# A change to a kernel

A Trainium2 kernel in Tile for eight cores. Each change is traced through the code before it is run; then its result is given, and at the end why.

## The inputs

From the reference program:

~~~python
kernel_name = 'mk_hybrid_d1_jaxref_r4_33d7ad'
~~~

The reference program's inputs, by name, type and shape, before any split over the cores:

~~~text
L0_attn_a_x: bfloat16 [8, 1024, 256]
L0_attn_a_wq: bfloat16 [256, 256]
L0_attn_a_bq: bfloat16 [256]
L0_attn_a_wk: bfloat16 [256, 256]
L0_attn_a_bk: bfloat16 [256]
L0_attn_a_wv: bfloat16 [256, 256]
L0_attn_a_bv: bfloat16 [256]
L0_attn_a_wo: bfloat16 [256, 256]
L0_attn_a_bo: bfloat16 [256]
L0_attn_a_w3d: bfloat16 [3, 256]
L0_attn_a_b3d: bfloat16 [3]
L0_attn_b_Wkqv: bfloat16 [16, 256, 48]
L0_attn_b_bkqv: bfloat16 [16, 48]
L0_ffn_W_r: bfloat16 [256, 256]
L0_ffn_W_k: bfloat16 [256, 256]
L0_ffn_W_v: bfloat16 [256, 256]
L0_ffn_mu_r: bfloat16 [256]
L0_ffn_mu_k: bfloat16 [256]
~~~

## The kernel

This version passes the check below.

~~~python
import concourse.bass as bass
import concourse.tile as tile
from concourse import mybir
F = mybir.ActivationFunctionType
A = mybir.AluOpType
AX = mybir.AxisListType
f32 = mybir.dt.float32
bf = mybir.dt.bfloat16
GROUPS = [list(range(8))]
EPS = 1e-5
LIMIT = 60.0
def input_shard_spec():
    return {"L0_attn_a_x": (("core_a", "core_b", "hbm"), None, None)}
class K:
    def __init__(self, tc, ins, outs):
        self.tc, self.nc, self.ins, self.outs = tc, tc.nc, ins, outs
    def dep(self, later, earlier, why="order"):
        self.tc.add_manual_dep(
            later.ins, earlier.ins.name,
            mybir.DependencyInfo(mybir.DependencyClass.NoSync, mybir.DependencyReason.DATA),
            reason=why)
    def cp(self, eng, out, in_):
        return self.nc.scalar.copy(out, in_) if eng == "a" else self.nc.vector.tensor_copy(out, in_)
    def load(self):
        nc, c, ins = self.nc, self.c, self.ins
        nc.scalar.preload_act_table_set("sqrt_and_others")
        x = ins["L0_attn_a_x"].rearrange("o (t p) d -> p (o t) d", p=128)
        self.x1 = c.tile([128, 8, 256], bf, name="x1")
        for b in range(4):
            nc.sync.dma_start(out=self.x1[:, 2 * b:2 * b + 2, :], in_=x[:, 2 * b:2 * b + 2, :])
        self.w3 = c.tile([3, 256], bf, name="w3")
        nc.gpsimd.dma_start(out=self.w3[:], in_=ins["L0_attn_a_w3d"][:, :])
        self.nat, self.cols = {}, {}
        def nat(n, key, eng):
            t = c.tile([128, 2, 256], bf, name="nat_" + n)
            eng.dma_start(out=t[:], in_=ins[key].rearrange("(c p) d -> p c d", p=128))
            self.nat[n] = t
        def col(n, key, eng):
            t = c.tile([128, 2], bf, name="col_" + n)
            eng.dma_start(out=t[:], in_=ins[key].rearrange("(c p) -> p c", p=128))
            self.cols[n] = t
        nat("wo", "L0_attn_a_wo", nc.scalar)
        nat("wv", "L0_attn_a_wv", nc.scalar)
        nat("wk", "L0_ffn_W_k", nc.scalar)
        nat("wr", "L0_ffn_W_r", nc.sync)
        nat("wz", "L0_ffn_W_v", nc.sync)
        col("muk", "L0_ffn_mu_k", nc.sync)
        col("mur", "L0_ffn_mu_r", nc.sync)
        col("bv", "L0_attn_a_bv", nc.sync)
        self.bo = c.tile([1, 256], bf, name="bo")
        nc.sync.dma_start(out=self.bo[:], in_=ins["L0_attn_a_bo"].rearrange("(o d) -> o d", o=1))
        self.wq_nat = c.tile([128, 2, 16, 48], bf, name="wq_nat")
        wsrc = ins["L0_attn_b_Wkqv"].rearrange("h (c p) f -> p c h f", p=128)
        for cc in range(2):
            nc.sync.dma_start(out=self.wq_nat[:, cc], in_=wsrc[:, cc])
        self.bk = c.tile([1, 16, 48], bf, name="bk")
        nc.sync.dma_start(out=self.bk[:], in_=ins["L0_attn_b_bkqv"].rearrange("(o h) f -> o h f", o=1))
    def consts(self):
        nc, c = self.nc, self.c
        self.ones = c.tile([128, 512], bf, name="ones")
        nc.vector.memset(self.ones[:], 1.0)
        idt = c.tile([128, 128], bf, name="idt")
        nc.vector.memset(idt[:], 1.0)
        nc.gpsimd.affine_select(idt[:], idt[:], pattern=[[1, 128]], compare_op=A.is_equal, fill=0.0,
                                base=0, channel_multiplier=-1)
        self.idt = idt
        self.mhalf = c.tile([128, 8], f32, name="mhalf")
        nc.vector.memset(self.mhalf[:], -0.5)
        self.negm = c.tile([128, 128], bf, name="negm")
        nc.vector.memset(self.negm[:], -1.0 / 256)
        self.RQ = c.tile([128, 8, 18], bf, name="RQ")
        self.RK = c.tile([128, 8, 18], bf, name="RK")
        nc.vector.memset(self.RQ[:], 1.0)
        nc.vector.memset(self.RK[:], 1.0)
        self.Vp = c.tile([128, 8, 257], bf, name="Vp")
        nc.vector.memset(self.Vp[:, :, 256:257], 1.0)
        self.rs1 = c.tile([128, 8], f32, name="rs1")
    def consts_late(self):
        nc, c = self.nc, self.c
        self.e0 = c.tile([128, 128], bf, name="e0")
        nc.gpsimd.memset(self.e0[:], 0.0)
        nc.gpsimd.memset(self.e0[0:1, :], 1.0)
        self.xnT = []
        for l in range(2):
            t = c.tile([128, 2, 1026], bf, name=f"xnT_f{l}")
            nc.gpsimd.memset(t[:, :, 0:2], 0.0)
            self.xnT.append(t)
        self.V = c.tile([128, 8, 16, 17], bf, name="V")
        nc.gpsimd.memset(self.V[:, :, :, 16:17], 1.0)
    def transposed(self, name):
        nc = self.nc
        src = self.nat[name]
        p = self.pm.tile([128, 2, 256], bf, tag="m", name="wT_ps")
        for dc in range(2):
            for cc in range(2):
                nc.tensor.transpose(p[:, cc, dc * 128:dc * 128 + 128], src[:, dc, cc * 128:cc * 128 + 128], self.idt[:])
        return p
    def weights_a(self):
        nc, c = self.nc, self.c
        p = self.pm.tile([128, 2, 4], bf, tag="m", name="w3_ps")
        for cc in range(2):
            nc.tensor.transpose(p[:, cc, 0:3], self.w3[:, cc * 128:cc * 128 + 128], self.idt[0:3, 0:3])
        w3T = c.tile([128, 2, 3], bf, name="w3T")
        nc.vector.tensor_copy(w3T[:], p[:, :, 0:3])
        p = self.pm.tile([128, 2, 3], f32, tag="m", name="w3c_ps")
        for cc in range(2):
            nc.tensor.matmul(p[:, cc, :], lhsT=self.idt[:], rhs=w3T[:, cc, :], start=True, stop=False)
            for c2 in range(2):
                nc.tensor.matmul(p[:, cc, :], lhsT=self.negm[:], rhs=w3T[:, c2, :], start=False, stop=c2 == 1)
        self.w3T = c.tile([128, 2, 3], bf, name="w3c")
        nc.vector.tensor_copy(self.w3T[:], p[:])
    def weights_vo1(self):
        nc, c = self.nc, self.c
        p = self.transposed("wo")
        self.woT = c.tile([128, 2, 256], bf, name="woT")
        nc.scalar.copy(self.woT[:], p[:])
    def weights_vo2(self):
        nc, c = self.nc, self.c
        woT = self.woT
        self.vo_ps = p = self.pm.tile([128, 2, 256], f32, tag="m", name="wvo_ps")
        for cc in range(2):
            for ec in range(2):
                nc.tensor.matmul(p[:, cc, :], lhsT=self.nat["wv"][:, ec, cc * 128:cc * 128 + 128], rhs=woT[:, ec, :],
                                 start=ec == 0, stop=ec == 1)
        self.wvo = c.tile([128, 2, 256], bf, name="wvo")
        nc.scalar.copy(self.wvo[:], p[:])
    def weights_vo3(self):
        nc, c = self.nc, self.c
        woT = self.woT
        for cc in range(2):
            p = self.pm.tile([128, 256], f32, tag="m", name="wvm_ps")
            nc.tensor.matmul(p[:], lhsT=self.idt[:], rhs=self.wvo[:, cc, :], start=True, stop=False)
            for c2 in range(2):
                nc.tensor.matmul(p[:], lhsT=self.negm[:], rhs=self.wvo[:, c2, :], start=False, stop=c2 == 1)
            if cc == 0:
                self.wvc = c.tile([128, 2, 256], bf, name="wvc")
            nc.scalar.copy(self.wvc[:, cc, :], p[:])
        pb = self.pm.tile([128, 256], f32, tag="m", name="ba_ps")
        bvb = c.tile([128, 2, 128], bf, name="bvb")
        nc.gpsimd.tensor_copy(bvb[:], self.cols["bv"][:, :, None].broadcast_to([128, 2, 128]))
        for ec in range(2):
            nc.tensor.matmul(pb[:], lhsT=bvb[:, ec, :], rhs=woT[:, ec, :], start=ec == 0, stop=False)
        nc.tensor.matmul(pb[:], lhsT=self.ones[0:1, 0:128], rhs=self.bo[:], start=False, stop=True)
        ba = c.tile([128, 256], f32, name="ba")
        nc.scalar.copy(ba[:], pb[:])
        self.ba = ba
    def x1bias(self, t):
        self.nc.gpsimd.tensor_tensor(self.x1b[:, t, :], self.x1[:, t, :], self.ba[:], A.add)
    def weights_ffn1(self, k):
        nc, c = self.nc, self.c
        n, mu = (("wk", "muk"), ("wr", "mur"))[k]
        m32 = c.tile([128, 2, 2], f32, name="mu_" + n)
        nc.gpsimd.tensor_copy(m32[:, 0, :], self.cols[mu][:])
        nc.gpsimd.tensor_scalar(m32[:, 1, :], self.cols[mu][:], -1.0, 1.0, A.mult, A.add)
        p = self.transposed(n)
        w = c.tile([128, 2, 2, 256], bf, name="fw_" + n)
        for s in range(2):
            for cc in range(2):
                nc.scalar.activation(w[:, s, cc, :], p[:, cc, :], F.Copy, scale=m32[:, s, cc:cc + 1])
        self.fw[n] = w
    def weights_ffn2(self):
        nc, c = self.nc, self.c
        p = self.transposed("wz")
        w = c.tile([128, 2, 256], bf, name="fw_wz")
        nc.scalar.activation(w[:], p[:], F.Copy, scale=0.5)
        self.fw["wz"] = w
    def weights_qkv(self):
        nc, c = self.nc, self.c
        self.wv_ = c.tile([128, 3, 2, 256], bf, name="wkqv")
        for f in range(3):
            for cc in range(2):
                nc.gpsimd.tensor_copy(self.wv_[:, f, cc].rearrange("p (h f) -> p h f", f=16),
                                      self.wq_nat[:, cc, :, 16 * f:16 * f + 16])
        self.bV = c.tile([128, 256], bf, name="bV")
        nc.gpsimd.memset(self.bV[:], 0.0)
        nc.gpsimd.tensor_copy(self.bV[0:1].rearrange("p (h f) -> p h f", f=16), self.bk[:, :, 32:48])
        bq = c.tile([1, 256], bf, name="bq")
        nc.gpsimd.tensor_copy(bq[:].rearrange("p (h f) -> p h f", f=16), self.bk[:, :, 16:32])
        pb = self.pm.tile([128, 2], f32, tag="m", name="bq_ps")
        for g in range(2):
            nc.tensor.matmul(pb[:, g:g + 1], lhsT=bq[:, 128 * g:128 * g + 128], rhs=self.e0[0:1, 0:1], start=True, stop=True)
        self.bQ = c.tile([128, 2], f32, name="bQ")
        nc.vector.tensor_scalar(self.bQ[:], pb[:], 0.25, None, A.mult)
    def head_masks(self):
        nc, c = self.nc, self.c
        ind = c.tile([128, 8], bf, name="ind")
        nc.gpsimd.memset(ind[:], 1.0)
        nc.gpsimd.affine_select(ind[:], ind[:], pattern=[[-16, 8]], compare_op=A.is_ge, fill=0.0, base=0,
                                channel_multiplier=1)
        nc.gpsimd.affine_select(ind[:], ind[:], pattern=[[16, 8]], compare_op=A.is_ge, fill=0.0, base=15,
                                channel_multiplier=-1)
        self.ind = ind
        self.ind4 = c.tile([128, 4], bf, name="ind4")
        nc.gpsimd.tensor_tensor(self.ind4[:], ind[:, 0:4], ind[:, 4:8], A.add)
    def head_masks2(self):
        nc, c = self.nc, self.c
        self.hm4 = c.tile([128, 4, 256], bf, name="hm4")
        nc.vector.tensor_copy(self.hm4[:], self.ind4[:, :, None].broadcast_to([128, 4, 256]))
    def head_masks3(self):
        nc, c = self.nc, self.c
        self.hm = c.tile([128, 8, 256], bf, name="hm")
        self.dep(nc.gpsimd.tensor_copy(self.hm[:], self.ind[:, :, None].broadcast_to([128, 8, 256])), self.lastpow)
    def stats(self, x, nt, rs=None):
        nc, w = self.nc, self.w
        st = w.tile([128, 2, 6], f32, tag="st", name="st")
        mv = w.tile([128, 2, 2], f32, tag="mv", name="mv")
        if rs is None:
            rs = w.tile([128, 2], f32, tag="rs", name="rs")
        ve = w.tile([128, 2], f32, tag="ve", name="ve")
        for t in range(nt):
            nc.vector.bn_stats(st[:, t, :], x[t])
        for t in range(nt):
            nc.vector.bn_aggr(mv[:, t, :], st[:, t, :])
        nc.vector.tensor_scalar(ve[:, 0:nt], mv[:, 0:nt, 1], EPS, None, A.add)
        self.lastpow = nc.gpsimd.tensor_tensor(rs[:, 0:nt], ve[:, 0:nt], self.mhalf[:, 0:nt], A.pow)
        return mv, rs
    def rawT(self, b):
        nc = self.nc
        p = self.pm.tile([128, 2, 256], bf, tag="m", name="xT_ps")
        for t in range(2):
            for cc in range(2):
                nc.tensor.transpose(p[:, cc, t * 128:t * 128 + 128], self.x1[:, 2 * b + t, cc * 128:cc * 128 + 128], self.idt[:])
        self.cp("a", self.aT[:, :, 256 * b:256 * b + 256], p[:])
    def pos(self):
        nc, w = self.nc, self.w
        nt = 8
        p = self.pm.tile([128, nt, 3], f32, tag="m", name="pos_ps")
        for t in range(nt):
            for cc in range(2):
                a = 128 * t
                nc.tensor.matmul(p[:, t, :], lhsT=self.aT[:, cc, a:a + 128], rhs=self.w3T[:, cc], start=cc == 0, stop=cc == 1)
        Q, R = self.RQ, self.RK
        Qv = Q[:, :, 0:12].rearrange("p t (a b j) -> p t a b j", a=2, b=2)
        Rv = R[:, :, 0:12].rearrange("p t (a b j) -> p t b a j", a=2, b=2)
        pr = w.tile([128, nt, 3], f32, tag="pr", name="pr")
        nc.vector.tensor_tensor(pr[:], p[:], self.rs1[:, :, None].broadcast_to([128, nt, 3]), A.mult)
        pb = pr[:, :, None, :].broadcast_to([128, nt, 2, 3])
        pt = w.tile([128, nt, 3], f32, tag="ptl", name="ptl")
        pq = w.tile([128, nt, 3], f32, tag="pq", name="pq")
        sv = w.tile([128, nt, 1], f32, tag="sv", name="sv")
        sr = w.tile([128, nt, 1], f32, tag="sr", name="sr")
        nc.vector.tensor_copy(Qv[:, :, 0], pb)
        nc.vector.tensor_tensor(Qv[:, :, 1], pb, Qv[:, :, 0], A.subtract)
        nc.vector.tensor_tensor(pt[:], Qv[:, :, 0, 0], Qv[:, :, 1, 0], A.add)
        nc.vector.tensor_scalar(Rv[:, :, 0], Qv[:, :, 0], -2.0, None, A.mult)
        nc.vector.tensor_tensor(pq[:], pt[:], pt[:], A.mult)
        nc.vector.tensor_scalar(Rv[:, :, 1], Qv[:, :, 1], -2.0, None, A.mult)
        nc.vector.reduce_sum(sv[:], pq[:], axis=AX.X)
        nc.vector.tensor_copy(Q[:, :, 12:13], sv[:])
        nc.vector.tensor_tensor(sr[:], sv[:], Q[:, :, 12:13], A.subtract)
        nc.vector.tensor_copy(Q[:, :, 13:14], sr[:])
        nc.vector.tensor_tensor(Q[:, :, 14:15], sr[:], Q[:, :, 13:14], A.subtract)
        nc.vector.tensor_copy(R[:, :, 15:18], Q[:, :, 12:15])
    def posT(self, b):
        nc = self.nc
        ps = self.pm.tile([18, 2, 256], bf, tag="m", name="posT_ps")
        for t in range(2):
            i = 2 * b + t
            nc.tensor.transpose(ps[:, 0, 128 * t:128 * t + 128], self.RQ[:, i], self.idt[:])
            nc.tensor.transpose(ps[:, 1, 128 * t:128 * t + 128], self.RK[:, i], self.idt[:])
        self.cp("d" if b % 2 == 0 else "a", self.RT[:, :, 256 * b:256 * b + 256], ps[:])
    def g_vproj(self, b, e):
        nc = self.nc
        p = self.pm.tile([128, 2, 256], f32, tag="m", name="vp_ps")
        for t in range(2):
            for cc in range(2):
                nc.tensor.matmul(p[:, t, :], lhsT=self.aT[:, cc, 256 * b + 128 * t:256 * b + 128 * t + 128],
                                 rhs=self.wvc[:, cc, :], start=cc == 0, stop=cc == 1)
        yield 1024, 0
        for t in range(2):
            i = 2 * b + t
            if e == "a":
                nc.scalar.activation(self.Vp[:, i, 0:256], p[:, t, :], F.Copy, scale=self.rs1[:, i:i + 1])
            else:
                nc.vector.tensor_scalar(self.Vp[:, i, 0:256], p[:, t, :], self.rs1[:, i:i + 1], None, A.mult)
        self.E(e, 662, 528)
    def dist(self, b):
        nc, w = self.nc, self.w
        n = 512 * b + 384
        d = self.c.tile([128, n], f32, name=f"dist{b}")
        out = []
        blocks = [(j, 256 * b, 256, 256 * j) for j in range(2 * b + 1)] + [(2 * b + 1, 256 * b + 128, 128, 256 * (2 * b + 1))]
        for lo in range(0, n, 1024):
            hi = min(n, lo + 1024)
            s = self.ps.tile([128, 1024], f32, tag="sc", name="sq_ps")
            for (j, q0, nq, off) in blocks:
                if lo <= off < hi:
                    nc.tensor.matmul(s[:, off - lo:off - lo + nq], lhsT=self.RT[:, 1, 128 * j:128 * j + 128],
                                     rhs=self.RT[:, 0, q0:q0 + nq], start=True, stop=True)
            nc.vector.tensor_scalar(d[:, lo:hi], s[:, 0:hi - lo], 0.0, None, A.max)
            out.append(nc.scalar.activation(d[:, lo:hi], d[:, lo:hi], F.Sqrt))
        self.d[b] = d
        return out
    def expa(self, b):
        nc = self.nc
        n = 512 * b + 384
        P = self.c.tile([128, n], bf, name=f"Pa{b}")
        out = [nc.scalar.activation(P[:], self.d[b][:], F.Exp, scale=-0.25)]
        for t in range(2):
            off = 256 * (2 * b) if t == 0 else 256 * (2 * b + 1)
            self.gate = nc.gpsimd.affine_select(P[:, off:off + 128], P[:, off:off + 128], pattern=[[1, 128]], compare_op=A.is_ge,
                                    fill=0.0, base=0, channel_multiplier=-1)
        self.Pa[b] = P
        return out
    def g_ava(self, i0, nt):
        nc, w = self.nc, self.w
        for i in range(i0, i0 + nt):
            b, t = i // 2, i % 2
            P = self.Pa[b]
            o = self.pm.tile([128, 257], f32, tag="m", name="oa_ps")
            for j in range(i + 1):
                off = 256 * j + 128 * t if j <= 2 * b else 256 * j
                nc.tensor.matmul(o[:], lhsT=P[:, off:off + 128], rhs=self.Vp[:, j, :], start=j == 0, stop=j == i)
                if j % 3 == 2 and j < i:
                    yield 768, 0
            yield 257 * (i % 3 + 1), 0
            rd = w.tile([128, 1], f32, tag="rd", name="rd")
            nc.vector.reciprocal(rd[:], o[:, 256:257])
            nc.vector.scalar_tensor_tensor(self.x2[:, i, :], o[:, 0:256], rd[:], self.x1b[:, i, :], A.mult, A.add)
            self.D(620)
    def D(self, ns, after=0.0):
        self.tD = max(self.tD, self.pe + 100, after) + ns + 50
        return self.tD
    def C(self, ns, after=0.0):
        self.tA = max(self.tA, self.pe + 120, after) + ns
        return self.tA
    def E(self, eng, d, a):
        return (self.C(a) if eng == "a" else self.D(d)) + 120
    def g_ln(self, x, nt, dst, e):
        ms = self.stats(x, nt)
        yield 0, self.D(480 * nt + 200) + 600 + 160 * nt
        nc, w = self.nc, self.w
        mv, rs = ms
        p = self.pm.tile([128, 2, 256], bf, tag="m", name="lnT_ps")
        xns = []
        for t in range(nt):
            xn = w.tile([128, 256], bf, tag="xn", name="xn")
            nc.vector.tensor_scalar(xn[:], x[t], mv[:, t, 0:1], rs[:, t:t + 1], A.subtract, A.mult)
            xns.append(xn)
        yield 0, self.D(256 * nt) + 100
        for t in range(nt):
            for cc in range(2):
                nc.tensor.transpose(p[:, cc, t * 128:t * 128 + 128], xns[t][:, cc * 128:cc * 128 + 128], self.idt[:])
        yield 256 * nt, 0
        self.cp(e, dst, p[:, :, 0:nt * 128])
        yield 0, self.E(e, 198 + 66 * nt, 478)
    def g_ffn(self, l, xin, xout, i0, nt, e):
        nc, w = self.nc, self.w
        T = self.xnT[l]
        n = nt * 128
        t0 = 2 + 128 * i0
        yield from self.g_ln([xin[:, i0 + t, :] for t in range(nt)], nt, T[:, :, t0:t0 + n], e)
        while self.shifted[l, "in"] < i0:
            yield 0, self.pe + 100
        self.shifted[l, "in"] = i0 + nt
        pk = self.pm.tile([128, 2, 256], f32, tag="m", name="k_ps")
        q = 0
        for m in range(2):
            for s in range(2):
                for cc in range(2):
                    nc.tensor.matmul(pk[:, m, 0:n], lhsT=self.fw["wk"][:, s, cc, 128 * m:128 * m + 128],
                                     rhs=T[:, cc, t0 - s:t0 - s + n], start=(s == 0 and cc == 0), stop=(s == 1 and cc == 1))
                    q += n
                    if q >= 768:
                        yield q, 0
                        q = 0
        kr = w.tile([128, 2, n], bf, tag="kr", name="kr")
        if e == "a":
            nc.scalar.activation(kr[:], pk[:, :, 0:n], F.Relu)
            r0 = self.C(51 + 0.833 * 2 * n)
        else:
            nc.vector.tensor_scalar(kr[:], pk[:, :, 0:n], 0.0, None, A.max)
        k2 = w.tile([128, 2, n], bf, tag="k2", name="k2")
        if e == "a" and nt == 1:
            nc.scalar.activation(k2[:], kr[:], F.Square)
            rk = self.C(264) + 200
        else:
            nc.vector.tensor_tensor(k2[:], kr[:], kr[:], A.mult)
            rk = self.D(335, r0 + 120 if e == "a" else self.D(598)) + 100
        pr = self.pm.tile([128, 2, 256], f32, tag="m", name="r_ps")
        for t in range(nt):
            for s in range(2):
                for cc in range(2):
                    a = t0 - s + 128 * t
                    nc.tensor.matmul(pr[:, t, :], lhsT=T[:, cc, a:a + 128], rhs=self.fw["wr"][:, s, cc, :],
                                     start=(s == 0 and cc == 0), stop=(s == 1 and cc == 1))
                    q += 256
                    if q >= 768:
                        yield q, 0
                        q = 0
        yield q, 0
        th = w.tile([128, nt, 256], bf, tag="th", name="th")
        act = nc.scalar.activation(th[:], pr[:, 0:nt, :], F.Tanh, scale=0.5)
        if l == 0:
            self.later.append(act)
        rt = self.C(478)
        yield 0, rk
        pv = self.pm.tile([128, 2, 256], f32, tag="m", name="v_ps")
        for t in range(nt):
            for m in range(2):
                nc.tensor.matmul(pv[:, t, :], lhsT=k2[:, m, 128 * t:128 * t + 128], rhs=self.fw["wz"][:, m, :],
                                 start=m == 0, stop=m == 1)
            yield 512, 0
        u = w.tile([128, nt, 256], bf, tag="u", name="u")
        nc.vector.scalar_tensor_tensor(u[:], th[:], 1.0, pv[:, 0:nt, :], A.add, A.mult)
        nc.vector.tensor_tensor(xout, u[:], xin[:, i0:i0 + nt, :], A.add)
        self.D(300 * nt + 168 * nt + 100, rt + 100)
    def g_qkv(self, i0, nt, e):
        nc = self.nc
        n = 128 * nt
        sl = slice(128 * i0, 128 * i0 + n)
        yield from self.g_ln([self.x3[:, i0 + t, :] for t in range(nt)], nt, self.bT[:, :, sl], e)
        wk, wq, wv = self.wv_[:, 0], self.wv_[:, 1], self.wv_[:, 2]
        pq = self.pm.tile([128, 2, 256], f32, tag="m", name="qq_ps")
        for g in range(2):
            for cc in range(2):
                nc.tensor.matmul(pq[:, g, 0:n], lhsT=wq[:, cc, 128 * g:128 * g + 128], rhs=self.bT[:, cc, sl],
                                 start=cc == 0, stop=cc == 1)
            yield 2 * n, 0
        q = self.qall[:, :, sl]
        for g in range(2):
            if e == "a" and g == 1:
                nc.scalar.activation(q[:, g, :], pq[:, g, 0:n], F.Identity, bias=self.bQ[:, g:g + 1], scale=0.25)
            else:
                nc.vector.tensor_scalar(q[:, g, :], pq[:, g, 0:n], 0.25, self.bQ[:, g:g + 1], A.mult, A.add)
        rq = self.D(2 * n + 130)
        s4 = slice(128 * (i0 - 4), 128 * (i0 - 4) + n)
        if i0 < 4:
            for g in range(2):
                nc.vector.tensor_tensor(self.QT4[:, g, :, sl], q[:, g][:, None, :].broadcast_to([128, 4, n]), self.hm4[:, :, 0:n], A.mult)
                rq = self.D(2.15 * n + 60)
        else:
            for g in range(2):
                nc.vector.tensor_tensor(self.QT[:, g, :, s4], q[:, g][:, None, :].broadcast_to([128, 8, n]), self.hm[:, :, 0:n], A.mult)
                rq = self.D(4.3 * n + 60)
        pk = self.pm.tile([128, 2, 256], f32, tag="m", name="kk_ps")
        for g in range(2):
            for cc in range(2):
                nc.tensor.matmul(pk[:, g, 0:n], lhsT=wk[:, cc, 128 * g:128 * g + 128], rhs=self.bT[:, cc, sl],
                                 start=cc == 0, stop=cc == 1)
            yield 2 * n, 0
        self.cp(e, self.KT[:, :, sl], pk[:, :, 0:n])
        rq = max(rq, self.E(e, 300 * nt, 51 + 214 * nt))
        p = self.pm.tile([128, 2, 256], f32, tag="m", name="vv_ps")
        for t in range(nt):
            a = 128 * (i0 + t)
            for cc in range(2):
                nc.tensor.matmul(p[:, t, :], lhsT=self.bT[:, cc, a:a + 128], rhs=wv[:, cc, :], start=cc == 0, stop=False)
            nc.tensor.matmul(p[:, t, :], lhsT=self.e0[:], rhs=self.bV[:], start=False, stop=True)
            yield 768, 0
        self.cp(e, self.V[:, i0:i0 + nt, :, 0:16], p[:, 0:nt].rearrange("p t (h f) -> p t h f", f=16))
        yield 0, max(rq, self.E(e, 300 * nt, 51 + 214 * nt)) + 100
    def g_layer1(self, i0, nt, e):
        b = i0 // 2
        if i0 % 2 == 0:
            yield from self.g_vproj(b, e)
            if b not in self.Pa:
                self.later.extend(self.expa(b))
            if b == 0:
                self.later.extend(self.expa(1) + self.expa(2))
                self.C(2107)
                self.weights_ffn1(1)
                self.weights_ffn2()
                self.run_pe(1024, 1024)
                self.C(1910)
            yield 0, self.C(430 * (b + 1)) + 850
            if b:
                self.x1bias(2 * b)
                self.x1bias(2 * b + 1)
        while any(k not in self.Pa for k in range(b + 1)):
            yield 0, self.pe + 100
        yield from self.g_ava(i0, nt)
        yield from self.g_ffn(0, self.x2, self.x3[:, i0:i0 + nt, :], i0, nt, e)
        if i0 == 2:
            self.head_masks3()
        yield from self.g_qkv(i0, nt, e)
        self.done.update(range(i0, i0 + nt))
    def steps(self):
        out = []
        for i in range(8):
            for g in range(2):
                for jj in range(i + 1):
                    out.append((i, i if jj == 0 else jj - 1, g))
        return out
    def score(self, st, rowtiled):
        i, j, g = st
        nc = self.nc
        qs, ks = slice(128 * i, 128 * i + 128), slice(128 * j, 128 * j + 128)
        s = self.ps.tile([128, 2, 512], f32, tag="sc", name="s_ps")
        if i >= 4:
            qs = slice(128 * (i - 4), 128 * (i - 4) + 128)
        if rowtiled or i < 4:
            for m in range(2):
                rows = slice(64 * m, 64 * m + 64)
                q = self.QT4[rows, g, :, qs] if i < 4 else self.QT[rows, g, 4 * m:4 * m + 4, qs]
                nc.tensor.matmul(s[:, m, :], lhsT=self.KT[rows, g, ks], rhs=q,
                                 start=True, stop=True, tile_position=(64 * m, 0))
            self.run_pe(0, 512, 535)
        else:
            for m in range(2):
                nc.tensor.matmul(s[:, m, :], lhsT=self.KT[:, g, ks], rhs=self.QT[:, g, 4 * m:4 * m + 4, qs],
                                 start=True, stop=True)
            self.run_pe(1024, 1024)
        return s
    def expb(self, st, s):
        i, j, g = st
        nc = self.nc
        p = self.pp.tile([128, 8, 128], bf, tag="p", name="p")
        nc.scalar.activation(p[:].rearrange("p h q -> p (h q)"), s[:].rearrange("p m n -> p (m n)"), F.Exp)
        if j == i:
            nc.gpsimd.affine_select(p[:], p[:], pattern=[[0, 8], [1, 128]], compare_op=A.is_ge, fill=0.0, base=0,
                                    channel_multiplier=-1)
        return p
    def avb(self, st, p):
        i, j, g = st
        nc, w = self.nc, self.w
        if self.avcnt.get(i, 0) == 0:
            self.av = self.pa.tile([128, 16, 17], f32, tag="av", name="av")
        n = self.avcnt.get(i, 0)
        self.avcnt[i] = n + 1
        total = 2 * (i + 1)
        av = self.av
        for q in range(8):
            h = 8 * g + q
            nc.tensor.matmul(av[:, h, :], lhsT=p[:, q, :], rhs=self.V[:, j, h, :],
                             start=n == 0 and q == 0, stop=n == total - 1 and q == 7, skip_group_check=True)
        if n == total - 1:
            rd = w.tile([128, 16], f32, tag="rdb", name="rdb")
            nc.vector.reciprocal(rd[:], av[:, :, 16])
            o = w.tile([128, 256], bf, tag="ob", name="ob")
            nc.vector.tensor_tensor(o[:].rearrange("p (h f) -> p h f", f=16), av[:, :, 0:16],
                                    rd[:, :, None].broadcast_to([128, 16, 16]), A.mult)
            nc.vector.tensor_tensor(self.x4[:, i, :], o[:], self.x3[:, i, :], A.add)
            self.D(1000)
            self.tiles_done.add(i)
    def g_out(self, cc, k, i0, nt):
        yield from self.g_ffn(1, self.x4, self.x5[k][:], i0, nt, "d")
        self.gather(cc, k, i0, nt)
    def run_pe(self, cols, count, ns=0.0):
        t0 = self.pe
        self.hist = [x for x in self.hist if x[0] > t0 - 3413]
        warm = sum(x[1] for x in self.hist) >= 3100
        self.pe += cols * (0.52 if warm else 0.84) + ns * (0.62 if warm else 1.0)
        self.hist.append((self.pe, count))
    def count(self):
        return sum(x[1] for x in self.hist if x[0] > self.pe - 3413)
    def dummy(self, out=None):
        if out is None:
            if self.fill is None:
                self.fill = self.ps.tile([128, 256], f32, tag="sc", name="fill")
            out = self.fill[:]
        self.nc.tensor.matmul(out, lhsT=self.idt[:], rhs=self.x1[:, 0, :], start=True, stop=True)
        self.run_pe(256, 256)
    def main(self, cc):
        self.done, self.tiles_done, self.avcnt, self.fill = set(), set(), {}, None
        steps = self.steps()
        self.pe = self.tA = self.tD = 0.0
        self.hist = []
        self.shifted = {(0, "in"): 0, (1, "in"): 0}
        work = [[self.g_layer1(i0, nt, "a" if i0 < 4 else "d"), 0.0, k]
                for k, (i0, nt) in enumerate(((0, 1), (1, 1), (2, 2), (4, 2), (6, 2)))]
        outs = list(enumerate(self.chunks))
        pend = []
        free = [0.0, 0.0]
        nexts = 0
        self.nb = 0
        while work or nexts < len(steps) or pend or outs:
            while outs and all(t in self.tiles_done for t in range(outs[0][1][0], sum(outs[0][1]))):
                k, (i0, nt) = outs.pop(0)
                work.append([self.g_out(cc, k, i0, nt), self.pe, 10 + k])
            cand = []
            if nexts < len(steps) and steps[nexts][0] in self.done:
                cand.append((free[0], 0, None))
            if pend:
                cand.append((min(x[0] for x in pend), 1, None))
            for it in work[:4]:
                cand.append((it[1], 2 + it[2], it))
            ready = [x for x in cand if x[0] <= self.pe]
            if not ready:
                t = min(x[0] for x in cand)
                if nexts == 0 and t - self.pe > 120 and self.count() < 3900:
                    self.dummy()
                else:
                    self.pe = t
                continue
            _, kind, it = min(ready, key=lambda x: x[1])
            if kind == 0:
                st = steps[nexts]
                nexts += 1
                if 7 in self.done:
                    if self.nb < 8:
                        self.bound_piece(self.nb)
                    elif self.nb == 8:
                        self.bound()
                    elif self.nb == 10:
                        self.bound_send(cc)
                    self.nb += 1
                if nexts == len(steps) - 4:
                    self.bound_read()
                sc = self.score(st, self.count() > 4000)
                self.tA = max(self.tA, self.pe + 150) + 904
                free = [free[1], self.tA + 120]
                p = self.expb(st, sc)
                pend.append([self.tA + (1300 if st[0] == st[1] else 120), st, p])
            elif kind == 1:
                x = min(pend, key=lambda x: x[0])
                pend.remove(x)
                self.avb(x[1], x[2])
                self.run_pe(0, 136, 230)
            else:
                try:
                    cols, after = next(it[0])
                    if cols:
                        self.run_pe(cols, cols)
                    it[1] = after
                except StopIteration:
                    work.remove(it)
        loads, (self.unsafe,) = self.nc.values_load_multi_w_load_instructions(self.fi[0:1, 0:1], min_val=0, max_val=128)
        for x in loads:
            if x.ins.engine == mybir.EngineType.SP:
                self.dep(x, self.stored)
    def bound_piece(self, k):
        nc = self.nc
        src, sl = (self.qall, self.KT)[k // 4], slice(256 * (k % 4), 256 * (k % 4) + 256)
        nc.vector.reduce_max(self.mx[:, k // 4, :, k % 4:k % 4 + 1], src[:, :, sl], axis=AX.X, apply_absolute_value=True)
    def bound(self):
        nc, w = self.nc, self.w
        m = w.tile([128, 2, 2, 1], f32, tag="mxa", name="mxa")
        nc.vector.reduce_max(m[:], self.mx[:], axis=AX.X)
        pr = w.tile([128, 2], bf, tag="mxp", name="mxp")
        nc.vector.tensor_tensor(pr[:], m[:, 0, :, 0], m[:, 1, :, 0], A.mult)
        self.mxp = pr
        self.bd = self.c.tile([128, 8, 16], bf, name="bd")
        self.dep(nc.gpsimd.tensor_copy(self.bd[:], self.hm[:, :, 0:16]), self.lastpow)
    def bound_send(self, cc):
        nc, w = self.nc, self.w
        p = self.pm.tile([128, 2], f32, tag="m", name="bnd_ps")
        nc.tensor.matmul(p[:], lhsT=self.bd[:].rearrange("p h f -> p (h f)"), rhs=self.mxp[:], start=True, stop=True)
        nc.vector.tensor_scalar(self.flag[:], p[:], LIMIT, None, A.is_gt)
        recv = cc.sems[len(self.chunks)]
        inc = cc.remote_dma_broadcast_einops(self.flags[:], self.flag[:], remote_sem=recv, repeat="R p f -> S p R f")
        cc.wait_inc(recv, inc, acquire=[self.flags[:]])
    def bound_read(self):
        nc, c = self.nc, self.c
        p = self.pm.tile([1, 16], f32, tag="m", name="flg_ps")
        nc.tensor.matmul(p[:], lhsT=self.ones[:, 0:1], rhs=self.flags[:].rearrange("p r f -> p (r f)"), start=True, stop=True)
        f = c.tile([1, 1], f32, name="flg")
        nc.vector.reduce_max(f[:], p[:], axis=AX.X)
        self.fi = c.tile([1, 1], mybir.dt.int32, name="fi")
        nc.vector.tensor_copy(self.fi[:], f[:])
    def safe_tile(self, i):
        nc, w = self.nc, self.w
        n = 128 * i + 128
        av = self.pa.tile([128, 16, 17], f32, tag="av", name="avs")
        for h in range(16):
            g, hh = h // 8, h % 8
            s = self.ps.tile([128, 1024], f32, tag="sc", name="ss_ps")
            for lo in range(0, n, 512):
                hi = min(n, lo + 512)
                if i < 4:
                    m = hh // 4
                    rows = slice(64 * m, 64 * m + 64)
                    nc.tensor.matmul(s[:, lo:hi], lhsT=self.QT4[rows, g, hh % 4, 128 * i:n], rhs=self.KT[rows, g, lo:hi],
                                     start=True, stop=True, tile_position=(64 * m, 0))
                else:
                    nc.tensor.matmul(s[:, lo:hi], lhsT=self.QT[:, g, hh, 128 * (i - 4):n - 512], rhs=self.KT[:, g, lo:hi],
                                     start=True, stop=True)
            sb = self.d[3]
            nc.vector.tensor_copy(sb[:, 0:n], s[:, 0:n])
            nc.gpsimd.affine_select(sb[:, 128 * i:n], sb[:, 128 * i:n], pattern=[[-1, 128]], compare_op=A.is_ge,
                                    fill=-3e38, base=0, channel_multiplier=1)
            m = w.tile([128, 1], f32, tag="sm", name="sm")
            nc.vector.reduce_max(m[:], sb[:, 0:n], axis=AX.X, negate=True)
            pb = self.Pa[3]
            nc.scalar.activation(pb[:, 0:n], sb[:, 0:n], F.Exp, bias=m[:])
            pt = self.pm.tile([128, 1024], bf, tag="m", name="spT_ps")
            for j in range(i + 1):
                nc.tensor.transpose(pt[:, 128 * j:128 * j + 128], pb[:, 128 * j:128 * j + 128], self.idt[:])
            pT = self.Pa[2]
            nc.scalar.copy(pT[:, 0:n], pt[:, 0:n])
            for j in range(i + 1):
                nc.tensor.matmul(av[:, h, :], lhsT=pT[:, 128 * j:128 * j + 128], rhs=self.V[:, j, h, :],
                                 start=h == 0 and j == 0, stop=h == 15 and j == i, skip_group_check=True)
        rd = w.tile([128, 16], f32, tag="rdb", name="rds")
        nc.vector.reciprocal(rd[:], av[:, :, 16])
        o = w.tile([128, 256], bf, tag="ob", name="os")
        nc.vector.tensor_tensor(o[:].rearrange("p (h f) -> p h f", f=16), av[:, :, 0:16],
                                rd[:, :, None].broadcast_to([128, 16, 16]), A.mult)
        nc.vector.tensor_tensor(self.x4[:, i, :], o[:], self.x3[:, i, :], A.add)
    def safe(self):
        nc, tc = self.nc, self.tc
        self.shifted[1, "in"] = 0
        for i in range(8):
            self.safe_tile(i)
        with tc.collective(replica_groups=GROUPS, shared_outs=[self.again[:]], sems=1) as cc:
            for b in range(4):
                for _ in self.g_ffn(1, self.x4, self.x5s[:, 2 * b:2 * b + 2, :], 2 * b, 2, "d"):
                    pass
            inc = cc.remote_dma_broadcast_einops(self.again[:], self.x5s[:].rearrange("p t d -> p (t d)"),
                                                 remote_sem=cc.sems[0], repeat="R p f -> S p R f")
            cc.wait_inc(cc.sems[0], inc, acquire=[self.again[:]])
            o = self.outs[0].rearrange("b (t p) d -> p b t d", p=128)
            for t in range(8):
                nc.sync.dma_start(out=o[:, :, t, :], in_=self.again[:, :, 256 * t:256 * t + 256])
    def gather(self, cc, idx, i0, nt):
        nc = self.nc
        recv = cc.sems[idx]
        ev = self.every[idx]
        x5 = self.x5[idx]
        inc = cc.remote_dma_broadcast_einops(ev[:], x5[:].rearrange("p t d -> p (t d)"), remote_sem=recv,
                                             repeat="R p f -> S p R f")
        cc.wait_inc(recv, inc, acquire=[ev[:]])
        o = self.outs[0].rearrange("b (t p) d -> p b t d", p=128)
        for t in range(nt):
            self.stored = nc.sync.dma_start(out=o[:, :, i0 + t, :], in_=ev[:, :, 256 * t:256 * t + 256])
    def run(self):
        tc, nc = self.tc, self.nc
        with tc.tile_pool(name="c", bufs=1) as self.c, tc.tile_pool(name="w", bufs=3) as self.w, \
                tc.tile_pool(name="pp", bufs=4) as self.pp, \
                tc.tile_pool(name="ps", bufs=2, space=bass.MemoryType.PSUM) as self.ps, \
                tc.tile_pool(name="pa", bufs=1, space=bass.MemoryType.PSUM) as self.pa, \
                tc.tile_pool(name="pm", bufs=3, space=bass.MemoryType.PSUM) as self.pm:
            c = self.c
            self.load()
            self.consts()
            self.aT = c.tile([128, 2, 1024], bf, name="aT")
            self.bT = c.tile([128, 2, 1024], bf, name="bT")
            self.RT = c.tile([18, 2, 1024], bf, name="RT")
            self.x1b = c.tile([128, 8, 256], bf, name="x1b")
            self.x2 = self.x1b
            self.x3 = c.tile([128, 8, 256], bf, name="x3")
            self.x4 = c.tile([128, 8, 256], bf, name="x4")
            self.KT = c.tile([128, 2, 1024], bf, name="KT")
            self.QT = c.tile([128, 2, 8, 512], bf, name="QT")
            self.QT4 = c.tile([128, 2, 4, 512], bf, name="QT4")
            self.d, self.Pa, self.fw = {}, {}, {}
            self.chunks = chunks = [(0, 2), (2, 2), (4, 2), (6, 1), (7, 1)]
            self.x5 = [c.tile([128, nt, 256], bf, name=f"x5_{k}") for k, (_, nt) in enumerate(chunks)]
            self.qall = c.tile([128, 2, 1024], bf, name="qall")
            self.mx = c.tile([128, 2, 2, 4], f32, name="mx")
            self.flag = c.tile([128, 2], bf, name="flag")
            self.flags = c.tile([128, 8, 2], bf, name="flags")
            self.x5s = self.x1
            self.again = nc.dram_tensor("again", [128, 8, 2048], bf)
            self.every = [c.tile([128, 8, nt * 256], bf, name=f"every{k}") for k, (_, nt) in enumerate(chunks)]
            sqs = []
            xs = [[self.x1[:, 2 * b + t, :] for t in range(2)] for b in range(4)]
            rs = [self.rs1[:, 2 * b:2 * b + 2] for b in range(4)]
            with tc.manual_schedule():
                fill = self.ps.tile([128, 512], f32, tag="sc", name="fill0")
                def dummies(n):
                    for _ in range(n):
                        nc.tensor.matmul(fill[:], lhsT=self.ones[:, 0:128], rhs=self.ones[:], start=True, stop=True)
                dummies(4)
                self.stats(xs[0], 2, rs[0])
                self.rawT(0)
                self.rawT(1)
                self.stats(xs[1], 2, rs[1])
                self.weights_a()
                self.rawT(2)
                self.rawT(3)
                for b in range(2, 4):
                    self.stats(xs[b], 2, rs[b])
                self.head_masks()
                self.pos()
                self.weights_vo1()
                dummies(2)
                self.weights_vo2()
                self.weights_ffn1(0)
                self.weights_vo3()
                dummies(2)
                for b in range(4):
                    self.posT(b)
                self.consts_late()
                self.x1bias(0)
                self.x1bias(1)
                for b in range(4):
                    sqs += self.dist(b)
                self.head_masks2()
                self.weights_qkv()
            self.later = []
            E = mybir.EngineType
            with tc.collective(replica_groups=GROUPS, shared_outs=[e[:] for e in self.every] + [self.flags[:]],
                               sems=len(chunks) + 1) as cc:
                with tc.manual_schedule(engines={E.PE, E.Activation}):
                    self.main(cc)
                for t in self.later:
                    for q in sqs:
                        self.dep(t, q)
            with tc.If(self.unsafe > 0):
                self.safe()
def kernel(tc, ins, outs):
    K(tc, ins, outs).run()
~~~

## The check

Each version is built for the chip and then run in the instruction-level simulator with its race detector on. The run must end, and the outputs must be finite and agree with the reference within bounds. A version can fail by a data race, a semaphore race, a deadlock, NaN or inf, wrong values, a read of memory that it has not written, or a refusal by the build. The simulator fills memory that was never written with NaN and refuses most reads of bytes that still belong to an earlier tile. Tile gives a tile its slot at its first write; tiles of one tag take their slots in the order in which the code first writes them, while other ready work may be reordered; a deadlock over slots is found when the kernel is built.

## Change 1, to the kernel above

~~~diff
--- before.py
+++ after.py
@@ -334,7 +334,7 @@
         p = self.pm.tile([128, 2, 256], bf, tag="m", name="lnT_ps")
         xns = []
         for t in range(nt):
-            xn = w.tile([128, 256], bf, tag="xn", name="xn")
+            xn = w.tile([128, 256], bf, tag="xn", name="xn", bufs=8)
             nc.vector.tensor_scalar(xn[:], x[t], mv[:, t, 0:1], rs[:, t:t + 1], A.subtract, A.mult)
             xns.append(xn)
         yield 0, self.D(256 * nt) + 100
@@ -782,7 +782,7 @@
             E = mybir.EngineType
             with tc.collective(replica_groups=GROUPS, shared_outs=[e[:] for e in self.every] + [self.flags[:]],
                                sems=len(chunks) + 1) as cc:
-                with tc.manual_schedule(engines={E.PE, E.Activation}):
+                with tc.manual_schedule(engines={E.PE, E.Activation, E.DVE}):
                     self.main(cc)
                 for t in self.later:
                     for q in sqs:
~~~

### Trace

1. The hunks.
   - Hunk 1: `w` tag "xn" goes from the pool's 3 slots to 8. The tile is [128, 256] bf16, 512 bytes per partition. It has one creation site, in `g_ln`.
   - Hunk 2: `E.DVE` joins PE and Activation in the manual schedule around `self.main(cc)`, so VectorE work traced there keeps code order. No index, shape or semaphore is edited.

2. Space. Growth is 5 * 512 = 2560 bytes. The large `c` tiles (`every` 32 KiB, `dist` 18, `QT` 16, `Pa` 9, `QT4` 8, `xnT` 8, the rest) plus `pp` 8 KiB come to about 180 KiB. The `w` tags add roughly 19 KiB with the new slots. The total is near 199 KiB, against about 208 usable on the Trainium skill's SBUF page. The growth fits.

3. What can fixed VectorE order break? Every data edge points backward in code order, so operands alone form no cycle. A cycle needs a first write waiting on a slot whose release lies later in code, with engines now unable to pass the blocked head. The tags to test are those held across a `yield`: "xn", "mv", "rs", "k2", "th" and PSUM "m".

4. "xn". `g_ln` writes `nt` tiles, then does `yield 0, self.D(256 * nt) + 100`, and only afterwards traces the transposes that read them. Another generator can write its xn meanwhile. `for it in work[:4]` admits four generators and `nt` is at most 2, so at most 8 tiles are held. The first four hold 1+1+2+2 = 6. With 3 slots a VectorE head could wait on a transpose later in PE order; 8 slots close that for every interleaving.

5. "mv" and "rs" keep 3 slots, written by `self.stats` and last read by the xn `tensor_scalar` after a yield. Can four be held? That would put a VectorE `bn_aggr` ahead of the VectorE read that frees its slot, a certain deadlock. The modelled clock is taken from the point where generator 0 runs `g_ava`, at cold rates:
   - generator 0: its stats resume near 2260 ns, including the 620 and 680 VectorE charges;
   - generator 1: two blocks later, its resume is near 3660;
   - generator 2: seven blocks, stats near 1950, resume near 6370. Three sets are held here;
   - generator 3: eleven blocks, about 2365 ns of PE time, so its stats come no earlier than about 4300.
   
   Before then generator 0 is ready at 2260 with a lower key, and generator 1 at 3660; both trace their xn and free two sets. The fourth set finds a slot. The estimate is approximate, but the margin is over one microsecond.

6. Later trips of "mv". The fifth layer-1 item enters `work[:4]` only after one finishes, and `g_out` items append behind it. Their stats charge `self.tD`, spreading the starts, while lower keys resume first. Four sets at once are not shown there, although the count has no static bound of 3.

7. "st", "ve", "kr", "u", "rd", "rdb", "ob". Each is written and last read inside one segment without a yield, for example `kr` then `k2`. Slot reuse always waits on an earlier instruction. Closed.

8. "k2" and "th" are held through the `r_ps` yields and `yield 0, rk`. Four holders need generator 3 past its LN and `k_ps` while generator 0 has not reached `pv`. Generator 0 takes the ACT branch (`e == "a" and nt == 1`), so its `rk` is short and its key is lowest. It finishes first.

9. "m", 3 banks. Timed waits such as `yield 0, self.D(256 * nt) + 100` come before the first write of `p`, or after the reader was traced. Open tiles yield with `after` 0, so a generator stays ready unless a lower key preempts it. Four open tiles would need a preemption chain four deep, in a PE order that was already fixed. A VectorE reader such as `tensor_scalar(q...)` waits on matmuls earlier in code, and stands behind the VectorE work traced before it.

10. Other VectorE crossings. `bound_send` computes `self.flag` before `bound_read` waits on `flags`, so in-order VectorE computes the flag before it waits. The one `av` slot is read by `reciprocal` and `tensor_tensor` before the next tile's first matmul in code. Pow on GpSimd feeds `rs`, and its inputs precede it. Semaphores for new orderings come from Tile, so no race appears.

11. Weighing. The values are unchanged. The riskiest place is "mv"/"rs", three slots under four possible generators; the closing line is `ready` picking `min(ready, key=lambda x: x[1])`, which resumes generators 0 and 1 before the fourth `stats`. The xn enlargement answers the one tag that clearly exceeded its slots. The forecast is a pass, with a build-time slot deadlock as the remaining risk.

Verdict before the run: it passes the check (chance of passing: 76 in 100).

### Result

The version passed the check.

## Why change 1 passed

A near version deadlocked:

~~~text
concourse.bass_interp.DeadlockException: Deadlock detected!
Tile xn_1197 (needed by I-1198, InstTensorScalarPtr from kernel.py::338) is waiting for a slot of tag 'xn' (without tag= or offset=, a tile's tag is its name) of pool 'w' (bufs=3); all of that tag's slots are held by xn_1190, xn_1192, xn_1195.
Tile lnT_ps_1189 (needed by I-1264, InstMatmult from kernel.py::343) is waiting for a slot of tag 'm' of pool 'pm' (bufs=3); all of that tag's slots are held by kk_ps_1237, qq_ps_1220, vv_ps_1256.
If the tiles on a line above must be live at the same time, raise bufs= for their tag or give some of them another tag.
[cut]
~~~

From that version to this one:

~~~diff
--- before.py
+++ after.py
@@ -335,5 +335,5 @@
         xns = []
         for t in range(nt):
-            xn = w.tile([128, 256], bf, tag="xn", name="xn")
+            xn = w.tile([128, 256], bf, tag="xn", name="xn", bufs=8)
             nc.vector.tensor_scalar(xn[:], x[t], mv[:, t, 0:1], rs[:, t:t + 1], A.subtract, A.mult)
             xns.append(xn)
~~~

The place most open to a cycle is the "xn" tag. `g_ln` writes `nt` tiles, yields at `yield 0, self.D(256 * nt) + 100`, and traces the transposes that read them only later. With VectorE in code order, a first write that lacks a slot stops every later VectorE instruction.

The near version had `bufs=3`. In its message xn_1197 waits while xn_1190, xn_1192 and xn_1195 hold the slots. The ids fit two two-tile LayerNorms, four tiles in all (likely; the message does not name the generators). The transpose at I-1264 into lnT_ps_1189 waits for a "m" slot held by qq_ps_1220, kk_ps_1237 and vv_ps_1256. The query projection is read by a VectorE `tensor_scalar` traced after I-1198, so the stopped queue likely keeps that slot, which closes the cycle.

Rule, from the code and the message: under a fixed order, a tag is safe when it has a slot for every tile open at once in code order, those opened within one segment beside the ones open across a yield included; with fewer, a first write may wait on a read traced after it, and a cycle becomes possible. `for it in work[:4]` admits four generators and `nt` is at most 2, so at most 8 are open. `bufs=8` meets that bound, so no xn write has to wait for a transpose traced after it, whatever the interleaving.

On a chip. No chip run of this version is shown, and a pass in the simulator leaves that open.

The trace in hindsight. The forecast was right. Step 4 decided it: four generators of at most two tiles give the bound of 8, and the near version's message names that very tag. Step 5 is false in its order: generator 0 is held at `yield 0, self.C(430 * (b + 1)) + 850` behind the `self.C(2107)` and `self.C(1910)` charges, so generator 1, ready from the start, traces its `g_ava` and its `stats` before generator 0 traces `g_ava`. The listed times and the three sets held at once therefore do not follow. Step 8 misplaces "th", which is first written after the `r_ps` yields. Steps 5, 6, 8 and 9 are not proofs: they rest on the code's modelled clock and on the keys that pick the next generator. The pass settles for this built order that "mv", "rs", "k2", "th" and "m" do not deadlock; it gives no static bound for them. Step 9 treats "m" alone, whereas the near message shows it as the second half of the cycle.

To carry over. When a manual schedule takes on another engine whose instructions come from interleaved generators, count for each tag the tiles open across a yield over all admitted generators, add those opened within one segment beside them, and compare that count with `bufs`.
